# Pacing of the indirect row gathers on the Pool queue, in both layers

A Trainium2 kernel in raw Bass, reviewed for correctness before it was run.

## The reference

~~~python
import numpy as np
import jax
import jax.numpy as jnp
def _softmax(x, axis=-1):
    return jax.nn.softmax(x, axis=axis)
def _gelu(x):
    return jax.nn.gelu(x, approximate=True)
def _silu(x):
    return jax.nn.silu(x)
def _sigmoid(x):
    return jax.nn.sigmoid(x)
def _layernorm(x, axis=-1, eps=1e-05):
    m = jnp.mean(x, axis=axis, keepdims=True)
    v = jnp.var(x, axis=axis, keepdims=True)
    return (x - m) / jnp.sqrt(v + eps)
def _scatter_add(tgt, idx, src, axis=0):
    return tgt.at[idx].add(src)
def _segment_sum(src, seg, n):
    return jax.ops.segment_sum(src, seg, n)
kernel_name = 'mk_adj_resnorm_d2_adj_r2_d3a5c9'
def setup_inputs(seed: int=0):
    np.random.seed(seed)
    _w = jnp.asarray
    def _rec_inputs():
        import jax
        import jax.numpy as jnp
        _gk = jax.random.key(seed)
        x = -0.0002928 + 1 * jax.random.normal(jax.random.fold_in(_gk, 1), (2048, 256), jnp.float32)
        _a = jax.random.bernoulli(jax.random.fold_in(_gk, 2), 0.000976562, (2048, 2048))
        adj = _a
        return (x, adj)
    x, adj = _rec_inputs()
    def _L0_gnn_setup():
        import jax, jax.numpy as jnp
        import numpy as np
        N = 4096
        D = 256
        NEG = -1e+30
        key = jax.random.key(seed)
        ks = jax.random.split(key, 5)
        neuron_states = jax.random.normal(ks[0], (N, D), dtype=jnp.float32)
        adjacency = jax.random.bernoulli(ks[1], 0.05, (N, N))
        Wq = jax.random.normal(ks[2], (D, D), dtype=jnp.float32) / np.sqrt(D)
        Wk = jax.random.normal(ks[3], (D, D), dtype=jnp.float32) / np.sqrt(D)
        Wv = jax.random.normal(ks[4], (D, D), dtype=jnp.float32) / np.sqrt(D)
        return {'neuron_states': neuron_states, 'adjacency': adjacency, 'Wq': Wq, 'Wk': Wk, 'Wv': Wv}
    _L0_gnn_all = _L0_gnn_setup()
    _L0_gnn_in = {k: v for k, v in _L0_gnn_all.items() if k in ('Wq', 'Wk', 'Wv')}
    del _L0_gnn_all
    def _L1_gnn_setup():
        import jax, jax.numpy as jnp
        import numpy as np
        N = 4096
        D = 256
        NEG = -1e+30
        key = jax.random.key(seed)
        ks = jax.random.split(key, 5)
        neuron_states = jax.random.normal(ks[0], (N, D), dtype=jnp.float32)
        adjacency = jax.random.bernoulli(ks[1], 0.05, (N, N))
        Wq = jax.random.normal(ks[2], (D, D), dtype=jnp.float32) / np.sqrt(D)
        Wk = jax.random.normal(ks[3], (D, D), dtype=jnp.float32) / np.sqrt(D)
        Wv = jax.random.normal(ks[4], (D, D), dtype=jnp.float32) / np.sqrt(D)
        return {'neuron_states': neuron_states, 'adjacency': adjacency, 'Wq': Wq, 'Wk': Wk, 'Wv': Wv}
    _L1_gnn_all = _L1_gnn_setup()
    _L1_gnn_in = {k: v for k, v in _L1_gnn_all.items() if k in ('Wq', 'Wk', 'Wv')}
    del _L1_gnn_all
    return {'x': x, 'adj': adj, 'L0_gnn_Wq': _L0_gnn_in['Wq'], 'L0_gnn_Wk': _L0_gnn_in['Wk'], 'L0_gnn_Wv': _L0_gnn_in['Wv'], 'L1_gnn_Wq': _L1_gnn_in['Wq'], 'L1_gnn_Wk': _L1_gnn_in['Wk'], 'L1_gnn_Wv': _L1_gnn_in['Wv']}
def reference(x, adj, L0_gnn_Wq, L0_gnn_Wk, L0_gnn_Wv, L1_gnn_Wq, L1_gnn_Wk, L1_gnn_Wv):
    import jax
    import jax.numpy as jnp
    def _L0_gnn_ref(neuron_states, adjacency, Wq, Wk, Wv):
        import jax, jax.numpy as jnp
        import numpy as np
        N = 4096
        D = 256
        NEG = -1e+30
        q = neuron_states @ Wq.T
        k = neuron_states @ Wk.T
        v = neuron_states @ Wv.T
        mask = adjacency.T
        scores = jnp.where(mask, q @ k.T, NEG)
        attn = jax.nn.softmax(scores, axis=1)
        attn = jnp.where(mask, attn, 0.0)
        return attn @ v
    def _L1_gnn_ref(neuron_states, adjacency, Wq, Wk, Wv):
        import jax, jax.numpy as jnp
        import numpy as np
        N = 4096
        D = 256
        NEG = -1e+30
        q = neuron_states @ Wq.T
        k = neuron_states @ Wk.T
        v = neuron_states @ Wv.T
        mask = adjacency.T
        scores = jnp.where(mask, q @ k.T, NEG)
        attn = jax.nn.softmax(scores, axis=1)
        attn = jnp.where(mask, attn, 0.0)
        return attn @ v
    x = _layernorm(x + _L0_gnn_ref(x, adj, L0_gnn_Wq, L0_gnn_Wk, L0_gnn_Wv), axis=-1)
    x = _layernorm(x + _L1_gnn_ref(x, adj, L1_gnn_Wq, L1_gnn_Wk, L1_gnn_Wv), axis=-1)
    return x
_drawn_inputs = setup_inputs
def setup_inputs(seed=0):
    import zlib
    import numpy as np
    out = dict(_drawn_inputs(seed))
    spreads = {}
    factors = {}
    for name, (base, spread) in spreads.items():
        noise = np.random.default_rng([zlib.crc32(name.encode()), seed]).standard_normal(out[name].shape)
        drawn = base * np.exp(spread * noise) if base else spread * noise
        out[name] = jnp.asarray(drawn.astype(out[name].dtype))
    for name, factor in factors.items():
        out[name] = (out[name] * factor).astype(out[name].dtype)
    return out
~~~

## The kernel before

This version passed the check below.

Parts that the change does not touch are left out, as marked.

~~~python
import concourse.bass as bass
from concourse import mybir
from contextlib import ExitStack
F32 = mybir.dt.float32
BF16 = mybir.dt.bfloat16
FP8 = mybir.dt.float8e4
U32 = mybir.dt.uint32
I32 = mybir.dt.int32
ALU = mybir.AluOpType
ACT = mybir.ActivationFunctionType
AX = mybir.AxisListType.X
P = 128
N = 2048
D = 256
T = N // P
H = D // P
LAYERS = 2
EPS = 1e-5
BANK = 512
TRUE_AS_FP8 = 2.0 ** -9
NO_EDGE = -(2.0 ** 100)
G = 16
NW = N // G
WT = P // G
QUARTERS = 4
QT = T // QUARTERS
HALVES = 2
HT = T // HALVES
KW = 16
KO = 16
S = 2
SLOTS = S + KO
CODES = 32
CODE0 = 127 + 7
LR = KO + 1
PAIRS = T // 2
SETUP_PAIRS = PAIRS
NEXT_FROM = 4
AHEAD = 4
def edges_and_dense(nc, x, adj, wq, wk, wv, out):
    ctx = ExitStack()
    with ctx:
        def sb(name, shape, dt=F32):
            return ctx.enter_context(nc.sbuf_tensor(name, shape, dt))
        def sem(name):
            return ctx.enter_context(nc.semaphore(name))
        x1_dram = nc.dram_tensor("x1_rows", (N, D), F32, kind="Internal").ap()
        X0 = sb("X0", [P, T, D])
        X1 = sb("X1", [P, T, D])
        X = [X0, X1, X0]
        adj_words = sb("adj_words", [P, T, N // 4], U32)
        W = sb("W", [P, LAYERS, 3, H, D])
        M = sb("M", [P, LAYERS, H, D])
        WvT = sb("WvT", [P, LAYERS, H, D])
        ident = sb("ident", [P, P])
        ones = sb("ones", [P, P])
        before = sb("before", [P, P])
        iota_q = sb("iota_q", [P, P])
        iota_k = sb("iota_k", [P, KO])
        edge = sb("edge", [P, 1])
        iota_w = sb("iota_w", [1, QT, NW], BF16)
        one_h = sb("one_h", [1, P], BF16)
        row = sb("row", [P, 1], I32)
        row_lo = sb("row_lo", [P, 1], I32)
        row_exp = sb("row_exp", [P, 1], I32)
        row_pow = sb("row_pow", [P, 1], I32)
        group = sb("group", [P, WT])
        pack = sb("pack", [P, WT], BF16)
        top = sb("top", [P, T, KW])
        d_u, d_w, d_e = (sb(n, [P, QT, S], U32) for n in "d_u d_w d_e".split())
        d_code = sb("d_code", [P, QT, S])
        d_row = sb("d_row", [P, T, S], U32)
        d_none = sb("d_none", [P, T, S])
        third = sb("third", [P, T, KW])
        nbr = sb("nbr", [P, T, KO])
        held = sb("held", [P, HT, KO])
        n_over = sb("n_over", [P, T])
        half = sb("half", [P, T])
        start_half = sb("start_half", [P, T])
        shift = sb("shift", [P, T])
        count = sb("count", [P, HALVES])
        per_query = sb("per_query", [P, T, LR])
        own = sb("own", [P, T, P])
        own_t = sb("own_t", [P, T, P])
        L = sb("L", [P, HT, LR])
        k_of = sb("k_of", [P, HT])
        k_hot = sb("k_hot", [P, T, KO])
        picked = sb("picked", [P, HT, KO])
        code_e = sb("code_e", [P, HT])
        e_row = sb("e_row", [P, T], U32)
        no_slot = sb("no_slot", [P, T, KO])
        over = sb("over", [P, 5])
        over1 = sb("over1", [P, 1])
        over2 = sb("over2", [P, 1])
        over_i = sb("over_i", [P, 1], I32)
        Q = sb("Q", [P, T, D])
        xt = sb("xt", [P, 2, 2, H, P])
        xd = sb("xd", [P, T, S, D])
        xo = sb("xo", [P, T, D])
        weight = sb("weight", [P, 2, 2, P])
        list_room = X1[:, 6:T, :].rearrange("p t d -> p (t d)")
        def lent(first, width, dt=F32):
            home = list_room if dt == F32 else list_room.bitcast(dt)
            return home[:, first * HT:(first + width) * HT].rearrange("p (t k) -> p t k", t=HT)
        keys = lent(0, NW)
        codes = lent(NW, CODES)
        word_u, word_w, first_e, second_e = (lent(NW + CODES + i * KW, KW, U32) for i in range(4))
        first_p, rest, second_p, code1, code2 = (lent(NW + CODES + i * KW, KW) for i in range(4, 9))
        prod = sb("prod", [P, 2 * (S + 1), D])
        dist = sb("dist", [P, HT, P])
        neg_e = sb("neg_e", [P, 2, 2])
        score_k = sb("score_k", [P, 2, 2, KO])
        slots = sb("slots", [P, 2, 2, SLOTS])
        neg_top = sb("neg_top", [P, 2, 2])
        exps = sb("exps", [P, 2, 2, SLOTS])
        total = sb("total", [P, T])
        recip = sb("recip", [P, 2])
        inv = sb("inv", [P, T])
        shifted = sb("shifted", [P, 2, 2])
        prob = sb("prob", [P, 2, 2])
        first_row = sb("first_row", [P, 2, 2, D])
        both_rows = sb("both_rows", [P, 2, 2, D])
        y_sb = sb("y_sb", [P, 2, 2, H, P])
        bn_pair = sb("bn_pair", [P, 2, 2, 6])
        moment = sb("moment", [P, 2, 2, 2])
        log_var = sb("log_var", [P, 2])
        root = sb("root", [P, 2, 2])
        off_mean = sb("off_mean", [P, 2, 2])
        eps = sb("eps", [P, 1])
        started = sb("started", [P, 8])
        all_xT = Q[:, :, :].rearrange("p t d -> p (t d)").rearrange("p (h n) -> p h n", h=H)
        all_prob = own[:, :, :].rearrange("p t e -> p (t e)")
        all_probT = own_t
        row_room = xd[:, :, :, :].rearrange("p t k d -> p (t k d)")
        not_adj = row_room[:, 0:N // 4].bitcast(U32).rearrange("p (t n) -> p t n", t=T)
        one_row, new_row = (row_room[:, 2 * D + i * D:3 * D + i * D] for i in range(2))
        one_qT = row_room[:, 4 * D:5 * D].rearrange("p (h n) -> p h n", h=H)
        bn = row_room[:, 5 * D:5 * D + 6 * T].rearrange("p (t k) -> p t k", t=T)
        mean2, gap, m2, mean, gap2, m2e, var_eps, std, rstd = (
            row_room[:, 5 * D + (6 + i) * T:5 * D + (7 + i) * T] for i in range(9))
        no_edge_ident = sb("no_edge_ident", [P, P], BF16)
        bn_row = sb("bn_row", [P, 6])
        row_top, row_neg_top, row_has, row_total, row_inv, row_scale = (
            sb(n, [P, 1]) for n in "row_top row_neg_top row_has row_total row_inv row_scale".split())
        PS = ctx.enter_context(nc.psum_tensor("PS", [P, 8, BANK], F32))
        names = """w_first w_in x_in x_rest_in memsets consts dc packed chained directs keyed counted off_ps off_read shifts
            dist_ready own_ready own_t_ps own_t_sb l_ps listed over_ready flag m_ps m_sb xt_ps xt_sb q_ps q_sb
            qe_ready s_done sk_in sk_ready masked topped me_ready ds_ready totalled first_in both_in p_ready a_ready
            y_ready y_sb_ready o_ready res stats spread logged rooted scaled normed normed_last x1_stored stored""".split()
        s = {n: sem(n) for n in names}
        names = """x_again no_edge_set no_edge staged xt_ps xt_sb q_ps q_sb slab scored topped neg_topped has exped
            t_ps t_act t_dve y_ps y_sb o_ps res stat moved inved scaled ln var_ready std_ready rstd_ready kept
            normed stored""".split()
        sa = {n: sem("all_" + n) for n in names}
        a_in = [sem(f"a_in{c}") for c in range(QUARTERS)]
        d_in = [sem(f"d_in{t}") for t in range(T)]
        o_in = [sem(f"o_in{t}") for t in range(T)]
        block = ctx.enter_context(nc.Block())
        def too_many(eng):
            eng.wait_ge(s["flag"], 1)
            return eng.If(eng.value_load(over_i[0:1, 0:1], min_val=0, max_val=P))
        def need(eng, name, value):
            if not isinstance(value, int) or value > 0:
                eng.wait_ge(s[name] if isinstance(name, str) else name, value)
        def tile(ap, t):
            return ap[:, bass.ds(t, 1), :].rearrange("p a d -> p (a d)")
        def halves(bank):
            return PS[:, bank, :].rearrange("p (j d) -> p j d", j=2)
        def words(t):
            return PS[:, t // QT, t % QT * NW:(t % QT + 1) * NW]
        def among(k):
            return 0 <= k < PAIRS
        def expanded(n, j):
            return PS[:, n % 2, j * D:j * D + D]
        def edge_tops(n):
            return PS[:, n % 2, 0:2]
        def list_bank(h):
            return 4 + 2 * h
        def own_t_bank(c):
            return (0, 1, 7, 6)[c]
        def projected_into(j):
            return PS[:, 5 - 2 * j, 0:D]
        def turned_for(layer, p):
            if layer == 0:
                return PAIRS + p - NEXT_FROM if NEXT_FROM <= p < PAIRS else None
            return 2 * PAIRS - 1 if p == 0 else None
        LATE = range(PAIRS + PAIRS - NEXT_FROM, 2 * PAIRS - 1)
        def last_pair(k):
            return k == PAIRS - 1
        @block.sync
        def _(sp):
            half_rows = N // 2
            def adjacency(c):
                at_q = c * QT * P // 4
                sp.dma_start(adj_words[:, :, at_q:at_q + QT * P // 4],
                             adj[:, at_q:at_q + QT * P // 4].rearrange("(t p) n -> p t n", p=P)).then_inc(a_in[c], 16)
            adjacency(0)
            adjacency(1)
            for i, w in enumerate((wq[0], wk[0])):
                sp.dma_start(W[:, 0, i, :, :], w.rearrange("(h p) d -> p h d", p=P)).then_inc(s["w_first"], 16)
            sp.dma_start(X0[:, 0:T // 2, :], x[0:half_rows, :].rearrange("(t p) d -> p t d", p=P)).then_inc(s["x_in"], 16)
            adjacency(2)
            adjacency(3)
            sp.dma_start(X0[:, T // 2:T, :], x[half_rows:N, :].rearrange("(t p) d -> p t d", p=P)).then_inc(s["x_rest_in"], 16)
            for n, i, w in ((0, 2, wv[0]), (1, 0, wq[1]), (1, 1, wk[1]), (1, 2, wv[1])):
                sp.dma_start(W[:, n, i, :, :], w.rearrange("(h p) d -> p h d", p=P)).then_inc(s["w_in"], 16)
            for layer, rows, name in ((0, x1_dram, "x1_stored"), (1, out, "stored")):
                for k in range(PAIRS - 1):
                    sp.wait_ge(s["normed"], (T - 1) * layer + 2 * (k + 1))
                    sp.dma_start(rows[2 * P * k:2 * P * (k + 1), :].rearrange("(t p) d -> p t d", p=P),
                                 X[layer + 1][:, 2 * k:2 * k + 2, :]).then_inc(s[name], 16)
                for t, done, nth in ((T - 2, "normed_last", layer + 1), (T - 1, "normed", (T - 1) * (layer + 1))):
                    sp.wait_ge(s[done], nth)
                    sp.dma_start(rows[P * t:P * (t + 1), :], X[layer + 1][:, t, :]).then_inc(s[name], 16)
            sp.wait_ge(s["stored"], 16 * (PAIRS + 1))
            with too_many(sp):
                sp.dma_start(X0[:, :, :], x.rearrange("(t p) d -> p t d", p=P)).then_inc(sa["x_again"], 16)
                sp.wait_ge(sa["normed"], LAYERS * T)
                sp.dma_start(out.rearrange("(t p) d -> p t d", p=P), X[LAYERS][:, :, :]).then_inc(sa["stored"], 16)
                sp.wait_ge(sa["stored"], 16)
        @block.gpsimd
        def _(pool):
            pool.memset(group[:, :], 1.0).then_inc(s["memsets"], 1)
            pool.iota(row[:, :], pattern=[[0, 1]], base=0, channel_multiplier=1).then_inc(s["consts"], 1)
            pool.memset(ident[:, :], 0.0).then_inc(s["memsets"], 1)
            pool.memset(before[:, :], 1.0).then_inc(s["memsets"], 1)
            pool.wait_ge(s["memsets"], 3)
            pool.affine_select(out=group[:, :], in_=group[:, :], compare_op=ALU.is_ge, fill=0.0, base=0,
                               pattern=[[-G, WT]], channel_multiplier=1).then_inc(s["memsets"], 1)
            pool.wait_ge(s["memsets"], 4)
            pool.affine_select(out=group[:, :], in_=group[:, :], compare_op=ALU.is_ge, fill=0.0, base=G - 1,
                               pattern=[[G, WT]], channel_multiplier=-1).then_inc(s["consts"], 1)
            pool.iota(iota_w[:, :, :], pattern=[[0, QT], [1, NW]], base=0, channel_multiplier=0,
                      allow_small_or_imprecise_dtypes=True).then_inc(s["consts"], 1)
            pool.memset(one_h[:, :], 1.0).then_inc(s["consts"], 1)
            pool.affine_select(out=ident[:, :], in_=ident[:, :], compare_op=ALU.not_equal, fill=1.0, base=0,
                               pattern=[[-1, P]], channel_multiplier=1).then_inc(s["consts"], 1)
            pool.affine_select(out=before[:, :], in_=before[:, :], compare_op=ALU.is_ge, fill=0.0, base=-1,
                               pattern=[[1, P]], channel_multiplier=-1).then_inc(s["consts"], 1)
            pool.memset(ones[:, :], 1.0).then_inc(s["consts"], 1)
            pool.memset(eps[:, :], EPS).then_inc(s["consts"], 1)
            pool.iota(iota_q[:, :], pattern=[[1, P]], base=0, channel_multiplier=0,
                      allow_small_or_imprecise_dtypes=True).then_inc(s["consts"], 1)
            pool.iota(iota_k[:, :], pattern=[[1, KO]], base=0, channel_multiplier=0,
                      allow_small_or_imprecise_dtypes=True).then_inc(s["consts"], 1)
            pool.iota(edge[:, :], pattern=[[0, 1]], base=0, channel_multiplier=1,
                      allow_small_or_imprecise_dtypes=True).then_inc(s["consts"], 1)
            def direct(rows, t):
                for k in range(S):
                    pool.indirect_dma_start(xd[:, t, k, :], None, rows,
                                            bass.IndirectOffsetOnAxis(ap=d_row[:, t, k:k + 1], axis=0)).then_inc(d_in[t], 16)
            def overflow(rows, t):
                pool.indirect_dma_start(xo[:, t, :], None, rows,
                                        bass.IndirectOffsetOnAxis(ap=e_row[:, t:t + 1], axis=0)).then_inc(o_in[t], 16)
            for c in (0, 1):
                pool.wait_ge(s["directs"], c + 1)
                for t in range(QT * c, QT * c + QT):
                    direct(x, t)
            pool.wait_ge(s["listed"], 1)
            for t in range(HT):
                overflow(x, t)
            for c in (2, 3):
                pool.wait_ge(s["directs"], c + 1)
                for t in range(QT * c, QT * c + QT):
                    direct(x, t)
            pool.wait_ge(s["listed"], 2)
            for t in range(HT, T):
                overflow(x, t)
            pool.wait_ge(s["x1_stored"], 16 * (PAIRS + 1))
            for t in range(T):
                if t >= AHEAD:
                    pool.wait_ge(s["s_done"], (S + 1) * (T + t - AHEAD + 1))
                direct(x1_dram, t)
                overflow(x1_dram, t)
            with too_many(pool):
                pool.memset(no_edge_ident[:, :], 0.0).then_inc(sa["no_edge_set"], 1)
                pool.wait_ge(sa["no_edge_set"], 1)
                pool.affine_select(out=no_edge_ident[:, :], in_=no_edge_ident[:, :], compare_op=ALU.not_equal,
                                   fill=NO_EDGE / TRUE_AS_FP8, base=0, pattern=[[-1, P]],
                                   channel_multiplier=1).then_inc(sa["no_edge"], 1)
                for layer in range(LAYERS):
                    if layer == 0:
                        pool.wait_ge(sa["x_again"], 16)
                    else:
                        pool.wait_ge(sa["normed"], layer * T)
                    with pool.Fori(0, T) as t:
                        pool.wait_ge(sa["xt_ps"], t + (layer * T + 1))
                        pool.tensor_copy(one_row[:, :], tile(X[layer], t)).then_inc(sa["staged"], 1)
                    with pool.Fori(0, T) as t:
                        pool.wait_ge(sa["res"], t + (layer * T + 2))
                        pool.tensor_copy(tile(X[layer + 1], t), new_row[:, :]).then_inc(sa["kept"], 1)
        @block.scalar
        def _(act):
            def weights(n, bank, into, nth):
                act.wait_ge(s["m_ps"], nth)
                act.activation(into[:, n, :, :], PS[:, bank, :].rearrange("p (h d) -> p h d", h=H), ACT.Copy).then_inc(s["m_sb"], 1)
            act.preload_act_table_set("natural_log_exp_and_others")
            def rows_turned(z):
                act.wait_ge(s["xt_ps"], z + 1)
                act.activation(xt[:, z % 2, :, :, :], PS[:, 6, :].rearrange("p (j h n) -> p j h n", j=2, h=H),
                               ACT.Copy).then_inc(s["xt_sb"], 1)
            def queries(z):
                k = z % PAIRS
                act.wait_ge(s["q_ps"], z + 1)
                if z >= PAIRS:
                    act.wait_ge(s["s_done"], 2 * (S + 1) * (k + 1))
                act.activation(Q[:, 2 * k:2 * k + 2, :], halves(7), ACT.Copy).then_inc(s["q_sb"], 1)
            def distances(h):
                act.wait_ge(s["shifts"], h + 1)
                need(act, "own_ready", HT * h)
                for t in range(HT * h, HT * h + HT):
                    act.activation(dist[:, t % HT, :], iota_q[:, :], ACT.Abs, bias=shift[:, t:t + 1]).then_inc(s["dist_ready"], 1)
            def own_turned(c):
                act.wait_ge(s["own_t_ps"], c + 1)
                act.activation(own_t[:, QT * c:QT * c + QT, :], PS[:, own_t_bank(c), :].rearrange("p (t q) -> p t q", t=QT),
                               ACT.Copy).then_inc(s["own_t_sb"], 1)
            weights(0, 4, M, 1)
            rows_turned(0)
            for z in range(1, 4):
                rows_turned(z)
                queries(z - 1)
            distances(0)
            queries(3)
            own_turned(0)
            own_turned(1)
            weights(0, 5, WvT, 2)
            for z in range(4, PAIRS):
                rows_turned(z)
                queries(z)
            def exponents(layer, p):
                n = layer * PAIRS + p
                act.wait_ge(s["topped"], n + 1)
                need(act, "both_in", 2 * (n - 1))
                for j in range(2):
                    t = 2 * p + j
                    act.activation(exps[:, n % 2, j, :], slots[:, n % 2, j, :], ACT.Exp, bias=neg_top[:, n % 2, j:j + 1],
                                   scale=-1.0, accum_out=total[:, t:t + 1]).then_inc(s["totalled"], 1)
            def first_rows(layer, p):
                n = layer * PAIRS + p
                act.wait_ge(s["totalled"], 2 * (n + 1))
                for j in range(2):
                    act.activation(first_row[:, n % 2, j, :], xd[:, 2 * p + j, 0, :], ACT.Copy,
                                   scale=exps[:, n % 2, j, 0:1]).then_inc(s["first_in"], 1)
            def overflow_weights(layer, p):
                n = layer * PAIRS + p
                act.wait_ge(s["ds_ready"], n + 1)
                act.activation(prob[:, n % 2, :], shifted[:, n % 2, :], ACT.Exp, scale=-1.0).then_inc(s["p_ready"], 1)
                act.wait_ge(s["p_ready"], n + 1)
                need(act, "y_ready", 2 * (n - 1))
                for j in range(2):
                    act.activation(weight[:, n % 2, j, :], own_t[:, 2 * p + j, :], ACT.Copy,
                                   scale=prob[:, n % 2, j:j + 1]).then_inc(s["a_ready"], 1)
            def summed(layer, p):
                n = layer * PAIRS + p
                act.wait_ge(s["y_ready"], 2 * (n + 1))
                need(act, "o_ready", 2 * (n - 1))
                act.activation(y_sb[:, n % 2, :, :, :], PS[:, 4, :].rearrange("p (j h n) -> p j h n", j=2, h=H),
                               ACT.Copy).then_inc(s["y_sb_ready"], 1)
            def roots(layer, p):
                n = layer * PAIRS + p
                act.wait_ge(s["spread"], 2 * (n + 1))
                act.activation(log_var[:, :], moment[:, n % 2, :, 1], ACT.Ln, bias=eps[:, 0:1]).then_inc(s["logged"], 1)
                act.wait_ge(s["logged"], n + 1)
                need(act, "scaled", n - 1)
                act.activation(root[:, n % 2, :], log_var[:, :], ACT.Exp, scale=-0.5).then_inc(s["rooted"], 1)
            def normal(layer, p):
                n = layer * PAIRS + p
                act.wait_ge(s["scaled"], n + 1)
                for j in range(1 if last_pair(p) else 0, 2):
                    xn = X[layer + 1][:, 2 * p + j, :]
                    act.activation(xn, xn, ACT.Identity, bias=off_mean[:, n % 2, j:j + 1],
                                   scale=root[:, n % 2, j:j + 1]).then_inc(s["normed"], 1)
            for layer in range(LAYERS):
                for p in range(PAIRS):
                    z = turned_for(layer, p)
                    if among(p - 1):
                        summed(layer, p - 1)
                    if among(p - 3):
                        normal(layer, p - 3)
                    if z is not None:
                        rows_turned(z)
                    exponents(layer, p)
                    first_rows(layer, p)
                    if layer == 0 and p == 1:
                        distances(1)
                    overflow_weights(layer, p)
                    if among(p - 2):
                        roots(layer, p - 2)
                    if z is not None:
                        queries(z)
                    if layer == 0 and p == 2:
                        own_turned(2)
                        own_turned(3)
                        weights(1, 7, M, 3)
                    if layer == 0 and p == 3:
                        weights(1, 6, WvT, 4)
                normal(layer, PAIRS - 3)
                summed(layer, PAIRS - 1)
                roots(layer, PAIRS - 2)
                if layer == 0:
                    rows_turned(LATE[0])
                    queries(LATE[0])
                normal(layer, PAIRS - 2)
                roots(layer, PAIRS - 1)
                normal(layer, PAIRS - 1)
                if layer == 0:
                    for z in LATE[1:]:
                        rows_turned(z)
                        queries(z)
            with too_many(act):
                for layer in range(LAYERS):
                    with act.Fori(0, T) as t:
                        act.wait_ge(sa["xt_ps"], t + (layer * T + 2))
                        act.activation(all_xT[:, :, bass.ds(t * P, P)],
                                       PS[:, 6, 0:D].rearrange("p (h n) -> p h n", h=H), ACT.Copy).then_inc(sa["xt_sb"], 1)
                    with act.Fori(0, T) as t:
                        act.wait_ge(sa["q_ps"], t + (layer * T + 1))
                        act.activation(one_qT[:, :, :], PS[:, 6, 0:D].rearrange("p (h n) -> p h n", h=H),
                                       ACT.Copy).then_inc(sa["q_sb"], 1)
                        act.wait_ge(sa["neg_topped"], t + (layer * T + 1))
                        act.activation(all_prob, PS[:, 0:4, :].rearrange("p b n -> p (b n)"), ACT.Exp,
                                       bias=row_neg_top[:, :], accum_out=row_total[:, :]).then_inc(sa["exped"], 1)
                        for c in (1, 3):
                            act.wait_ge(sa["t_ps"], t * 4 + (layer * T * 4 + c + 1))
                            act.activation(all_probT[:, 4 * c:4 * c + 4, :],
                                           PS[:, 5, :].rearrange("p (k n) -> p k n", k=4), ACT.Copy).then_inc(sa["t_act"], 1)
                        act.wait_ge(sa["y_ps"], t + (layer * T + 1))
                        act.activation(y_sb[:, 0, 0, :, :], PS[:, 7, 0:D].rearrange("p (h n) -> p h n", h=H),
                                       ACT.Copy).then_inc(sa["y_sb"], 1)
                    act.wait_ge(sa["var_ready"], layer + 1)
                    act.activation(std[:, :], var_eps[:, :], ACT.Sqrt).then_inc(sa["std_ready"], 1)
        @block.vector
        def _(dve):
            chains = {"c": 0, "inv": {}}
            def chain(op):
                op.then_inc(s["chained"], 1)
                chains["c"] += 1
                return chains["c"]
            def chained(nth=None):
                dve.wait_ge(s["chained"], nth or chains["c"])
            def moments(s, layer):
                dve.tensor_tensor(mean2[:, :], bn[:, :, 1], bn[:, :, 4], ALU.add).then_inc(s["ln"], 1)
                dve.tensor_tensor(gap[:, :], bn[:, :, 1], bn[:, :, 4], ALU.subtract).then_inc(s["ln"], 1)
                dve.tensor_tensor(m2[:, :], bn[:, :, 2], bn[:, :, 5], ALU.add).then_inc(s["ln"], 1)
                dve.wait_ge(s["ln"], 6 * layer + 3)
                dve.tensor_scalar(mean[:, :], mean2[:, :], 0.5, None, ALU.mult).then_inc(s["ln"], 1)
                dve.scalar_tensor_tensor(out=gap2[:, :], in0=gap[:, :], scalar=0.25, in1=gap[:, :],
                                         op0=ALU.mult, op1=ALU.mult).then_inc(s["ln"], 1)
                dve.tensor_scalar(m2e[:, :], m2[:, :], 1.0 / D, EPS, ALU.mult, ALU.add).then_inc(s["ln"], 1)
                dve.wait_ge(s["ln"], 6 * layer + 6)
                dve.tensor_tensor(var_eps[:, :], m2e[:, :], gap2[:, :], ALU.add).then_inc(s["var_ready"], 1)
                dve.wait_ge(s["std_ready"], layer + 1)
                dve.reciprocal(rstd[:, :], std[:, :]).then_inc(s["rstd_ready"], 1)
                dve.wait_ge(s["rstd_ready"], layer + 1)
            dve.memset(started[:, 0:1], 0.0).then_inc(s["res"], 1)
            dve.wait_ge(s["consts"], 2)
            chain(dve.tensor_scalar(row_lo[:, :], row[:, :], G - 1, None, ALU.bitwise_and))
            chained()
            chain(dve.tensor_scalar(row_exp[:, :], row_lo[:, :], 127 + 9 + 7, None, ALU.add))
            chained()
            chain(dve.tensor_scalar(row_pow[:, :], row_exp[:, :], 23, None, ALU.logical_shift_left))
            chained()
            dve.tensor_scalar(pack[:, :], group[:, :], row_pow[:, :].bitcast(F32), None, ALU.mult).then_inc(s["dc"], 1)
            def direct_rows(c):
                tiles = slice(QT * c, QT * c + QT)
                dve.wait_ge(s["packed"], c + 1)
                for t in range(QT * c, QT * c + QT):
                    chain(dve.max(top[:, t, 0:8], words(t)))
                chained()
                chain(dve.tensor_copy(d_u[:, :, :], top[:, tiles, 0:S]))
                chained()
                chain(dve.tensor_scalar(d_w[:, :, :], d_u[:, :, :], NW - 1, None, ALU.bitwise_and))
# ... lines 473 to 580 left out
            def products(layer, p, i):
# ... lines 582 to 584 left out
                if i == 0:
                    dve.wait_ge(s["q_sb"], n + 1)
                    need(dve, "s_done", 6 * n)
                if k < S:
                    if k == 0:
                        dve.wait_ge(d_in[t], 16 * S * (layer + 1))
                    dve.tensor_tensor_reduce(
                        out=prod[:, i, :], in0=Q[:, t, :], in1=xd[:, t, k, :], op0=ALU.mult, op1=ALU.add, scale=-1.0,
                        scalar=d_none[:, t, k:k + 1], accum_out=slots[:, n % 2, j, k:k + 1]).then_inc(s["s_done"], 1)
                else:
                    if j == 0:
                        dve.wait_ge(s["qe_ready"], n + 1)
                    dve.wait_ge(o_in[t], 16 * (layer + 1))
                    dve.tensor_tensor_reduce(
                        out=prod[:, i, :], in0=expanded(n, j), in1=xo[:, t, :], op0=ALU.mult, op1=ALU.add, scale=-1.0,
                        scalar=0.0, accum_out=neg_e[:, n % 2, j:j + 1]).then_inc(s["s_done"], 1)
            def edge_scores(layer, p):
                n = layer * PAIRS + p
                dve.wait_ge(s["s_done"], 6 * (n + 1))
                dve.tensor_tensor(score_k[:, n % 2, :, :], k_hot[:, 2 * p:2 * p + 2, :],
                                  neg_e[:, n % 2, :, None].to_broadcast([P, 2, KO]), ALU.mult).then_inc(s["sk_in"], 1)
# ... lines 606 to 662 left out
            def last_norm(layer):
                now = (layer * PAIRS + PAIRS - 1) % 2
                xn = X[layer + 1][:, T - 2, :]
                dve.tensor_scalar(xn, xn, moment[:, now, 0, 0:1], root[:, now, 0:1], ALU.subtract,
                                  ALU.mult).then_inc(s["normed_last"], 1)
            for layer in range(LAYERS):
# ... lines 669 to 987 left out
def kernel(**inputs):
# ... lines 989 to 993 left out
    for name, value in inputs.items():
# ... lines 995 to 998 left out
        ap[name] = nc.dram_tensor(f"in_{name}", a.shape, mybir.dt.from_np(a.dtype), kind="ExternalInput").ap()
    out = nc.dram_tensor("out", (N, D), F32, kind="ExternalOutput").ap()
# ... lines 1001 to 1004 left out
~~~

## The change

The Pool engine gathers neighbour rows into `xd` and overflow rows into `xo` with indirect DMAs. Until now only the second layer was paced, by waiting on the Vector engine's score count to stay `AHEAD` tiles in front. The new version paces every gather in both layers by the gathers themselves. A list `sent` records each gather's semaphore and target value, and before each new gather Pool waits for the one issued two before it, so at most two are in flight and Pool no longer follows the Vector engine's progress.

~~~diff
--- before.py
+++ after.py
@@ -35,9 +35,8 @@
 LR = KO + 1
 PAIRS = T // 2
 SETUP_PAIRS = PAIRS
 NEXT_FROM = 4
-AHEAD = 4
 def edges_and_dense(nc, x, adj, wq, wk, wv, out):
     ctx = ExitStack()
     with ctx:
         def sb(name, shape, dt=F32):
@@ -244,15 +243,24 @@
             pool.iota(iota_k[:, :], pattern=[[1, KO]], base=0, channel_multiplier=0,
                       allow_small_or_imprecise_dtypes=True).then_inc(s["consts"], 1)
             pool.iota(edge[:, :], pattern=[[0, 1]], base=0, channel_multiplier=1,
                       allow_small_or_imprecise_dtypes=True).then_inc(s["consts"], 1)
+            sent = []
+            def two_ago():
+                if len(sent) > 1:
+                    pool.wait_ge(*sent[-2])
             def direct(rows, t):
                 for k in range(S):
+                    two_ago()
                     pool.indirect_dma_start(xd[:, t, k, :], None, rows,
                                             bass.IndirectOffsetOnAxis(ap=d_row[:, t, k:k + 1], axis=0)).then_inc(d_in[t], 16)
+                    sent.append((d_in[t], 16 * (S * layer["now"] + k + 1)))
             def overflow(rows, t):
+                two_ago()
                 pool.indirect_dma_start(xo[:, t, :], None, rows,
                                         bass.IndirectOffsetOnAxis(ap=e_row[:, t:t + 1], axis=0)).then_inc(o_in[t], 16)
+                sent.append((o_in[t], 16 * (layer["now"] + 1)))
+            layer = {"now": 0}
             for c in (0, 1):
                 pool.wait_ge(s["directs"], c + 1)
                 for t in range(QT * c, QT * c + QT):
                     direct(x, t)
@@ -266,11 +274,10 @@
             pool.wait_ge(s["listed"], 2)
             for t in range(HT, T):
                 overflow(x, t)
             pool.wait_ge(s["x1_stored"], 16 * (PAIRS + 1))
+            layer["now"] = 1
             for t in range(T):
-                if t >= AHEAD:
-                    pool.wait_ge(s["s_done"], (S + 1) * (T + t - AHEAD + 1))
                 direct(x1_dram, t)
                 overflow(x1_dram, t)
             with too_many(pool):
                 pool.memset(no_edge_ident[:, :], 0.0).then_inc(sa["no_edge_set"], 1)
~~~

## The check

The check is the build for the chip, then a run in the instruction-level simulator with its race detector on. The run must end, and the outputs must be finite and agree with the reference within bounds. The ways it can end:

A. it passes
B. a data race: two accesses to the same memory (SBUF, PSUM or DRAM) that nothing orders, a PSUM bank conflict among them
C. a semaphore race: a wait that different increments can meet, or an increment or clear that is not ordered with a wait and can change what the wait sees
D. deadlock or hang: instructions wait on each other for ever, whether the build finds the cycle, the simulator stops, or the run times out
E. NaN or inf turns up in an output or on the way
F. wrong values: finite, but they differ from the reference by more than the check allows
G. a read of memory that was never written or still holds another tile's data, or an access out of bounds
H. the build refuses the kernel: no space, an operand or instruction that the hardware rules do not allow, or a check of the builder such as low-precision accumulation
I. the chip stops the program with an error

## The review, before the run

**Buffers after the `s_done` wait is removed.** Layer 1 overwrites `xd[:, t]` and `xo[:, t]`, which layer 0 read. The readers are the Vector products, the Scalar `first_rows`, the second-row sum and the TensorE overflow product.
- Pool still waits `s["x1_stored"]` at `16 * (PAIRS + 1)`, which is all nine layer-0 stores.
- Those stores wait for `normed` = 15 and `normed_last` = 1. Each normalisation follows its pair's scores, row sums and overflow product.
- Tiles 0 to 3 already relied on this wait alone. For tiles 14 and 15 the same chain covers the last readers. Safe.
- The read of `x1_dram` is ordered by the same wait.

**Index tiles.** `d_row` and `e_row` are still guarded by `directs` and `listed`. Safe.

**Deadlock.** Each new wait names a gather already issued on Pool, and that gather depends on nothing later. The targets are reachable: `d_in[t]` takes 16, 32, 48, 64 and `o_in[t]` takes 16, 32. Safe.

**Python scoping.** `layer = {"now": 0}` is bound before the first call to `direct`. The later `for layer in range(LAYERS)` rebinds the name only after the last call. Safe.

**Consumers.** The Vector engine still waits `d_in[t]` at `16 * S * (layer + 1)`, that is 32 and 64. Both gathers of the tile must finish to reach these values, so they are unambiguous. `o_in[t]` has one gather per layer, so 16 and 32 are unambiguous too.

**The new Pool waits on `d_in[t]`.** Both gathers of a tile (k = 0 and k = 1) add 16 to the same semaphore. `sent` records 16 for k = 0 and 32 for k = 1.

Layer 0, traced:
- Gather (0,0) and gather (0,1) go out with no wait, because `len(sent)` is 0 and then 1.
- Before (1,0), `sent[-2]` is `(d_in[0], 16)`. Both (0,0) and (0,1) are in flight and both increment `d_in[0]`.
- Before (1,1), `sent[-2]` is `(d_in[0], 32)`, which is the full count and sound.
- Before (2,0), the wait is `d_in[1] >= 16`, again with both gathers of tile 1 outstanding. Nothing between (1,0) and (1,1) waits for (1,0).

The pattern repeats for every tile. It also occurs at the hand-over to overflow, where `overflow(x, 0)` waits `d_in[7] >= 16`.

Layer 1 goes (t,0), (t,1), overflow t. Before overflow t, the wait is `d_in[t] >= 48`. The value starts at 32 and both gathers are outstanding. The waits at 64 and on `o_in[t]` are sound.

So the value 16 (or 48) can come from k = 0, from k = 1, or from a mix of their per-engine increments. The Trainium skill's DMA page says this directly: two DMAs in flight on one semaphore can satisfy an intermediate wait before the first has landed. It also says sharing a queue does not order completions. The wait therefore does not mean what `sent` claims.

No data is consumed on the strength of these waits, so values stay right. A detector of semaphore races should still object, because the second gather's increment is unordered with the wait. The old code never waited on a partial `d_in` count. It also splits loads over `w_first`/`w_in`, `x_in`/`x_rest_in` and `a_in[c]`, which fits a checker that demands this.

The least trusted place is `sent.append((d_in[t], 16 * (S * layer["now"] + k + 1)))` with k = 0, as used by `two_ago`. One semaphore per k, or waiting only on full tile counts, would close it. The remaining doubt is whether the detector treats gathers on one Pool queue as completing in order, in which case the kernel passes.

**Numerics, shapes and space** are unchanged.

Chances: A 25%, B 3%, C 67%, D 2%, E 0.5%, F 1%, G 0.5%, H 0.5%, I 0.5%.

Forecast: C

## The result

The version failed with a semaphore race.

~~~text
SemaphoreRace: Pool (I-148) waits for semaphore $191 d_in0 >= 16, which can be met by Pool (I-142) (incremented it to 16) and also by Pool (I-145) (incremented it to 32): on hardware the wait may pass after either.
~~~

## The repair

A later version passed the same check. Against the failing version:

~~~diff
--- before.py
+++ after.py
@@ -146,19 +146,19 @@
             dist_ready own_ready own_t_ps own_t_sb l_ps listed over_ready flag m_ps m_sb xt_ps xt_sb q_ps q_sb
             qe_ready s_done sk_in sk_ready masked topped me_ready ds_ready totalled first_in both_in p_ready a_ready
             y_ready y_sb_ready o_ready res stats spread logged rooted scaled normed normed_last x1_stored stored""".split()
         s = {n: sem(n) for n in names}
         names = """x_again no_edge_set no_edge staged xt_ps xt_sb q_ps q_sb slab scored topped neg_topped has exped
             t_ps t_act t_dve y_ps y_sb o_ps res stat moved inved scaled ln var_ready std_ready rstd_ready kept
             normed stored""".split()
         sa = {n: sem("all_" + n) for n in names}
         a_in = [sem(f"a_in{c}") for c in range(QUARTERS)]
-        d_in = [sem(f"d_in{t}") for t in range(T)]
+        d_in = [[sem(f"d_in{t}_{k}") for k in range(S)] for t in range(T)]
         o_in = [sem(f"o_in{t}") for t in range(T)]
         block = ctx.enter_context(nc.Block())
         def too_many(eng):
             eng.wait_ge(s["flag"], 1)
             return eng.If(eng.value_load(over_i[0:1, 0:1], min_val=0, max_val=P))
         def need(eng, name, value):
             if not isinstance(value, int) or value > 0:
                 eng.wait_ge(s[name] if isinstance(name, str) else name, value)
         def tile(ap, t):
@@ -246,20 +246,20 @@
                       allow_small_or_imprecise_dtypes=True).then_inc(s["consts"], 1)
             sent = []
             def two_ago():
                 if len(sent) > 1:
                     pool.wait_ge(*sent[-2])
             def direct(rows, t):
                 for k in range(S):
                     two_ago()
                     pool.indirect_dma_start(xd[:, t, k, :], None, rows,
-                                            bass.IndirectOffsetOnAxis(ap=d_row[:, t, k:k + 1], axis=0)).then_inc(d_in[t], 16)
-                    sent.append((d_in[t], 16 * (S * layer["now"] + k + 1)))
+                                            bass.IndirectOffsetOnAxis(ap=d_row[:, t, k:k + 1], axis=0)).then_inc(d_in[t][k], 16)
+                    sent.append((d_in[t][k], 16 * (layer["now"] + 1)))
             def overflow(rows, t):
                 two_ago()
                 pool.indirect_dma_start(xo[:, t, :], None, rows,
                                         bass.IndirectOffsetOnAxis(ap=e_row[:, t:t + 1], axis=0)).then_inc(o_in[t], 16)
                 sent.append((o_in[t], 16 * (layer["now"] + 1)))
             layer = {"now": 0}
             for c in (0, 1):
                 pool.wait_ge(s["directs"], c + 1)
                 for t in range(QT * c, QT * c + QT):
@@ -587,20 +587,19 @@
                 dve.tensor_scalar(over2[:, :], over1[:, :], 0.0, None, ALU.is_gt).then_inc(s["over_ready"], 1)
             def products(layer, p, i):
                 n = layer * PAIRS + p
                 j, k = divmod(i, S + 1)
                 t = 2 * p + j
                 if i == 0:
                     dve.wait_ge(s["q_sb"], n + 1)
                     need(dve, "s_done", 6 * n)
                 if k < S:
-                    if k == 0:
-                        dve.wait_ge(d_in[t], 16 * S * (layer + 1))
+                    dve.wait_ge(d_in[t][k], 16 * (layer + 1))
                     dve.tensor_tensor_reduce(
                         out=prod[:, i, :], in0=Q[:, t, :], in1=xd[:, t, k, :], op0=ALU.mult, op1=ALU.add, scale=-1.0,
                         scalar=d_none[:, t, k:k + 1], accum_out=slots[:, n % 2, j, k:k + 1]).then_inc(s["s_done"], 1)
                 else:
                     if j == 0:
                         dve.wait_ge(s["qe_ready"], n + 1)
                     dve.wait_ge(o_in[t], 16 * (layer + 1))
                     dve.tensor_tensor_reduce(
                         out=prod[:, i, :], in0=expanded(n, j), in1=xo[:, t, :], op0=ALU.mult, op1=ALU.add, scale=-1.0,
~~~

## Why

**The lines.** `direct` issues two gathers per tile, and both end in `.then_inc(d_in[t], 16)`. The change adds `sent.append((d_in[t], 16 * (S * layer["now"] + k + 1)))`, and `two_ago` waits on `sent[-2]` before the next gather. For k = 0 in layer 0 the recorded target is 16, which is half of what the tile's two gathers add to that semaphore.

**Order of events.**
- The first two gathers of the kernel, tile 0 with k = 0 and then k = 1, go out without a wait on any gather, because `sent` has 0 and then 1 entry.
- They leave `(d_in[0], 16)` and `(d_in[0], 32)` in `sent`.
- Before the gather for tile 1, k = 0, `sent[-2]` is `(d_in[0], 16)`. This is the only place in the Pool code that waits for `d_in[0]` at 16.

That matches the message: "Pool (I-148) waits for semaphore $191 d_in0 >= 16". Layer 0's two gathers on `d_in[0]` are the two increments it names, I-142 (to 16) and I-145 (to 32). Pool issued I-145 without waiting for I-142, so either can lift the value to 16. The Trainium skill's page "DMA: Bandwidth & Descriptors" goes further. Each DMA's 16 comes as single increments from engines that finish independently, so two DMAs in flight can reach 16 together before either has landed.

**Where else it occurs.** By the code, every k = 0 target has the same defect.
- In layer 0 it is the wait at 16 before the next tile's first gather, or before the overflow gather that follows the last direct one of a half.
- In layer 1 it is the wait at 48 before `overflow(x1_dram, t)`, where the value starts from 32.

The targets 32 and 64 need all of the tile's gathers so far, so only the full set meets them. Each `o_in[t]` gets one gather per layer. The tool's message reports only the first race, so the other places rest on reading the code.

**The repair.** `d_in` becomes one semaphore per tile and k. The gather increments `d_in[t][k]`, and `sent` records `16 * (layer["now"] + 1)`. Each semaphore now has one gather per layer, and layer 1 starts only after `x1_stored`. A wait at 16 or 32 can therefore be met by the named gather alone.

This is a cure and not a silencing: `two_ago` now really waits for the gather issued two before, which is what it was written to do. Three edits make up the cure and need each other: the allocation, the increment and the recorded target. The edit in `products`, `dve.wait_ge(d_in[t][k], 16 * (layer + 1))`, follows from the split, since `d_in[t]` is now a list. It also lets the k = 0 product start before the second gather has landed.

**What had nothing to do with it.** The removed `AHEAD` wait on `s_done` is not the cause. The repaired version leaves it out and passes, so `x1_stored` is enough for the check to order the reuse of `xd` and `xo`.

**Not settled.** The evidence does not show which instruction carries the wait numbered I-148, the wait itself or the gather behind it. A repair that keeps one semaphore per tile and waits only on full tile counts was not run.

## On a chip

By the DMA page of the Trainium skill the wait can pass on a chip before the first gather has landed, but by the code no data hangs on it: the Vector engine still waits for the full 32 or 64 on `d_in[t]`. Counting the waits, the loss is one extra gather in flight, three where two were meant, because the next wait in the sequence, where there is one, is on the k = 1 target, a full count. Whether a third gather in flight could hurt is not shown.

## The review in hindsight

The review named the fault and chose the right letter. The deciding step was the trace "Before (1,0), `sent[-2]` is `(d_in[0], 16)`. Both (0,0) and (0,1) are in flight and both increment `d_in[0]`." That is the very wait, value and pair of increments in the tool's message. Separating the sound targets (32, 64 and `o_in`) from the unsound ones on `d_in` (16 and 48) also holds on reading the code, though the message shows only a 16, and its first remedy, "One semaphore per k", is the repair that passed.

It was also right to clear the removed `s_done` wait through `x1_stored`, since the repaired version still runs without it. One supporting argument cannot be checked from the print. The split into `w_first`/`w_in`, `x_in`/`x_rest_in` and `a_in[c]` was said to fit a checker that demands this, but two loads share `w_first` and the lines that wait on these semaphores are not shown. The conclusion did not need it.

## What to carry to other kernels

When a change adds a wait on a DMA semaphore that was so far awaited only at its full count, list every DMA that can be in flight on that semaphore at the wait. If more than one can, any target strictly between the count that had landed before them and the count that all of them together reach is ambiguous, even when one engine issues them all in order, because the completions are not ordered. Give each DMA that is awaited singly a semaphore that no other DMA in flight increments. This applies to waits used only for pacing too: the checker refused this one although no data depended on it.
